# A change to a kernel

A Trainium2 kernel in raw Bass. Each change is traced through the code before it is run; then its result is given, and at the end why.

## The inputs

The reference program's inputs, by name, type and shape:

~~~text
x: float32 [6250, 256]
src: int32 [106250]
dst: int32 [106250]
edge_attr_128: float32 [106250, 128]
edge_weight1: float32 [106250, 1]
node_vec1: float32 [6250, 1]
node_vec1_n2: float32 [6250, 1]
L0_gnn_W1: float32 [256, 512]
L0_gnn_b1: float32 [512]
L0_gnn_g1: float32 [512]
L0_gnn_bt1: float32 [512]
L0_gnn_W2: float32 [512, 256]
L0_gnn_b2: float32 [256]
L0_gnn_g2: float32 [256]
L0_gnn_bt2: float32 [256]
L0_gnn_eps_gin: float32 []
L1_gnn_Wq: float32 [256, 256]
L1_gnn_bq: float32 [256]
L1_gnn_Wk: float32 [256, 256]
L1_gnn_bk: float32 [256]
L1_gnn_Wv: float32 [256, 256]
L1_gnn_bv: float32 [256]
L1_gnn_Wo: float32 [256, 256]
L1_gnn_bo: float32 [256]
L2_gnn_z_in: float32 [512, 256]
L2_gnn_z_out: float32 [512, 256]
L2_gnn_W_cent: float32 [1, 256]
L2_gnn_b_cent: float32 [256]
L2_gnn_W_vor: float32 [1, 256]
L2_gnn_b_vor: float32 [256]
L2_gnn_W_sum: float32 [128, 256]
L2_gnn_b_sum: float32 [256]
L3_gnn_W_in: float32 [256, 256]
L3_gnn_b_in: float32 [256]
L3_gnn_W_out: float32 [256, 256]
L3_gnn_b_out: float32 [256]
L3_gnn_W_ih: float32 [768, 512]
L3_gnn_b_ih: float32 [768]
L3_gnn_W_hh: float32 [768, 256]
L3_gnn_b_hh: float32 [768]
~~~

## The kernel

This version passes the check below. Parts that the changes do not touch are left out, as marked.

~~~python
import numpy as np
import concourse.bass as bass
from concourse import mybir
from contextlib import ExitStack
F32 = mybir.dt.float32
BF16 = mybir.dt.bfloat16
I32 = mybir.dt.int32
ALU = mybir.AluOpType
ACT = mybir.ActivationFunctionType
AX = mybir.AxisListType
P = 128
N, D, E, EA = 6250, 256, 106250, 128
# ... lines 13 to 16 left out
NW = -(-N // P)
NPAD = NW * P
TAIL = N - (NW - 1) * P
NC = -(-E // P) + 1
U = 16
IT = -(-(NC - 1 + NW - 1) // U)
STEPS = IT * U
# ... lines 24 to 28 left out
GROUPS = P // HEADS
# ... lines 30 to 46 left out
class Kit:
    pass
def sbuf(nc, ctx, name, shape, dt=F32):
# ... lines 50 to 53 left out
    def take(self, shape, dt=F32):
        words = int(np.prod(shape[1:])) * (2 if dt == BF16 else 4)
        words = -(-words // 4)
        part = self.region[0:shape[0], self.at:self.at + words]
# ... lines 58 to 66 left out
def psum(nc, ctx, name, shape, dt=F32):
    return ctx.enter_context(nc.psum_tensor(name, shape, dt))
def sems(nc, k, *names):
    new = [nc.alloc_semaphore(n) for n in names]
    k.stage_sems += new
    return new
def end_stage(nc, k):
    nc.clear_and_free_semaphores(k.stage_sems)
    k.stage_sems = []
    nc.all_engine_barrier()
# ... lines 77 to 86 left out
        room = Arena(k.big[:, :])
# ... lines 88 to 92 left out
        count = room.take([NW - 1, 1])
# ... lines 94 to 116 left out
        block = ctx.enter_context(nc.Block())
        @block.sync
        def _(sp):
            sp.dma_start(last_i[:, :], dst_rows[:, P - 1:P].rearrange("c o -> o c"),
                         allow_slow_non_contiguous=True).then_inc(s_last, 16)
            sp.dma_start(k.X, x_rows.rearrange("(w p) d -> p w d", p=P)).then_inc(s_x, 16)
            sp.dma_start(k.src_p, k.src_rows).then_inc(s_x, 16)
            sp.wait_ge(s_rel, 3 * RT)
            sp.dma_start(k.key_row[P:].rearrange("(t p e) -> p t e", p=P, e=P), key_f[:, :, :]).then_inc(s_rows, 16)
            sp.dma_start(k.key_row[P - 1:P].rearrange("(a b) -> a b", a=1), low_key[:, :]).then_inc(s_rows, 16)
            sp.wait_ge(s_rows, 32)
            sp.wait_ge(s_x, 32)
# ... lines 129 to 220 left out
    room = k.binning
    bin_i = room.take([P, NC], I32)
    bin_f = room.take([P, NC])
    count = room.take([NW, 2, NC // 2])
# ... lines 225 to 238 left out
    work = Kit()
    def sync(sp, s_sum):
        sp.wait_ge(s_fill, 3)
        for q in range(BIN_OCTS):
            sp.wait_ge(s_sum, q * OCT + 1)
            sp.dma_start(k.bin_rows[q * OCT * P:(q + 1) * OCT * P, :].rearrange("(p r) d -> p (r d)", p=P),
                         fill.rearrange("p r d -> p (r d)")).then_inc(s_filled, 16)
        sp.wait_ge(s_filled, 16 * BIN_OCTS)
# ... lines 247 to 274 left out
        def step(s):
            if COUNT_AT + 2 <= s < COUNT_AT + 2 + 4 * OCTS and s % 4 == 2:
                count_bins((s - COUNT_AT - 2) // 4)
            if s == LINE_AT + 8:
                first_chunks()
            if s == LINE_AT + 16:
                windows()
            if PLACE_AT + 2 <= s < PLACE_AT + 2 + 4 * OCTS and s % 4 == 2:
                rank((s - PLACE_AT - 2) // 4)
# ... lines 284 to 338 left out
        def step(s):
            if COUNT_AT <= s < COUNT_AT + 4 * OCTS and s % 4 == 0:
                mark(0, (s - COUNT_AT) // 4)
            if s - LINE_AT in lines:
                lines[s - LINE_AT]()
            if PLACE_AT <= s < PLACE_AT + 4 * OCTS and s % 4 == 0:
                mark(1, (s - PLACE_AT) // 4)
            if PLACE_AT + 5 <= s < PLACE_AT + 5 + 4 * OCTS and s % 4 == 1:
                place((s - PLACE_AT - 5) // 4)
# ... lines 348 to 351 left out
        part = bin_i
# ... lines 353 to 361 left out
    work.sync, work.tensor, work.vector, work.finish = sync, tensor, vector, finish
# ... lines 363 to 366 left out
        room = Arena(k.side)
# ... lines 368 to 370 left out
        s_zero, s_hot, s_sum, s_acc = sems(nc, k, *(f"l0_{n}" for n in ("zero", "hot", "sum", "acc")))
        s_row, row0 = k.s_row, k.rows_before
        k.rows_before += 16 * IT
        work = bin_positions(nc, k, ctx, room)
        block = ctx.enter_context(nc.Block())
        @block.gpsimd
        def _(pool):
            for s in range(STEPS):
                u = s % U
                if u % QUAD == 0 and s >= U:
                    pool.wait_ge(s_sum, s + QUAD - U)
                pool.indirect_dma_start(ring[:, u, 0:D], None, table, bass.IndirectOffsetOnAxis(
                    ap=k.idx[:, s:s + 1], axis=0)).then_inc(s_row[u], 16)
        @block.sync
        def _(sp):
            work.sync(sp, s_sum)
        @block.tensor
        def _(pe):
            beside = work.tensor(pe)
            pe.wait_ge(s_zero, 1)
            for s in range(STEPS):
                u = s % U
                pe.wait_ge(s_row[u], row0 + 16 * (s // U + 1))
                pe.wait_ge(s_hot, s + 1)
                if s >= 4:
                    pe.wait_ge(s_acc, s - 3)
                pe.matmul(sums[u % 4][:, 0:width], onehot[:, u % HALF, :], ring[:, u, 0:width],
                          start=True, stop=True).then_inc(s_sum, 1)
                beside(s)
# ... lines 400 to 423 left out
def node_window(w):
    return bass.ds(w * D, D)
# ... lines 426 to 435 left out
    for turn in range(0, (NW - 1 - lead) // PLACES):
        for part in range(PLACES):
# ... lines 438 to 441 left out
def early(w, n):
    return isinstance(w, int) and w < n
# ... lines 444 to 485 left out
def gin_mlp(nc, k, a):
    with ExitStack() as ctx:
        g = Kit()
        room = Arena(k.side)
# ... lines 490 to 499 left out
        part = room.take([P, 2, D])
# ... lines 501 to 511 left out
        gates = room.take([P, 4, D])
# ... lines 513 to 523 left out
        s_line, s_gate, s_both = sems(nc, k, "ng_line", "ng_gate", "ng_both")
        s_sent = sems(nc, k, "ng_sent0", "ng_sent1")
        combine, turn, copy_turned, hidden, s_t = gin_front(nc, k, g, "gina", s_stat)
        with nc.Block() as block:
            @block.sync
            def _(sp):
# ... lines 530 to 532 left out
                for n, name in enumerate(("L0_gnn_b1", "L0_gnn_g1", "L0_gnn_bt1")):
                    sp.dma_start(cols[:, n, :], a[name].rearrange("o (c p) -> p (o c)", p=P),
                                 allow_slow_non_contiguous=True).then_inc(s_w, 16)
# ... lines 536 to 549 left out
            def _(pool):
                def add_gates(w, slot, nodes):
                    pool.wait_ge(s_gate, w + 1)
                    if not early(w, 2):
                        pool.wait_ge(s_sent[slot], (w - slot) * 8)
                    pool.tensor_tensor(both[:, slot, :], gates[:, slot * 2, :], gates[:, slot * 2 + 1, :],
                                       ALU.add).then_inc(s_both, 1)
                over_windows(pool, (add_gates, 0))
            @block.vector
            def _(dve):
# ... lines 560 to 564 left out
                def measure(w, slot, nodes):
                    dve.wait_ge(s_t, w + 3)
                    for m in range(4):
                        ins = dve.bn_stats(stats[:, m, bass.ds(w * 6, 6)], g.tps[slot][:, m * P:m * P + nodes])
# ... lines 569 to 592 left out
            def _(pe):
                turn_z, hidden_t = turn(pe), hidden(pe)
                pe.wait_ge(s_w, 16 * 15)
                over_windows(pe, (turn_z, 0), (hidden_t, 1))
            @block.scalar
            def _(act):
                def gate(w, slot, nodes):
                    act.wait_ge(s_line, w * 2 + 2)
                    act.activation(gates[:, slot * 2:slot * 2 + 2, :], gates[:, slot * 2:slot * 2 + 2, :],
                                   ACT.Sigmoid).then_inc(s_gate, 1)
                over_windows(act, (gate, 2), (copy_turned(act), 0))
                act.wait_ge(s_norm1, 4)
                act.activation(root1[:, :], moments[:, :, 1], ACT.Sqrt, bias=k.eps[:, 0:1]).then_inc(s_root, 1)
        combine, turn, copy_turned, hidden, s_t = gin_front(nc, k, g, "ginb", s_act1)
        with nc.Block() as block:
            @block.gpsimd
            def _(pool):
                pool.memset(total[:, :], 0.0).then_inc(s_tot, 2)
                def column_sums(w, slot, nodes):
                    pool.wait_ge(s_usq, w + 1)
                    pool.wait_ge(s_tot, w * 2 + 2)
                    pool.sem_inc(s_tick, 1)
                    pool.tensor_tensor(total[0:nodes, 0:D], total[0:nodes, 0:D], k.acc[0:nodes, sum_window(w)],
                                       ALU.add).then_inc(s_tot, 1)
                    pool.tensor_tensor(total[0:nodes, D:2 * D], total[0:nodes, D:2 * D], squares[0:nodes, slot, :],
                                       ALU.add).then_inc(s_tot, 1)
                over_windows(pool, (column_sums, 4))
# ... lines 620 to 651 left out
            def _(act):
                act.sem_inc(s_act1, 2)
                def activate(w, slot, nodes):
                    act.wait_ge(s_t, w + 3)
                    act.wait_ge(s_x, w + 1)
                    for m in range(4):
                        ins = act.activation(act1[:, slot, m * P:(m + 1) * P], g.tps[slot][:, m * P:(m + 1) * P],
# ... lines 659 to 670 left out
            def _(pe):
                pe.sem_inc(s_x, 2)
                turn_z, hidden_t = turn(pe), hidden(pe)
                def product(w, slot, nodes):
                    pe.wait_ge(s_act1, w + 3)
                    pe.wait_ge(s_u, w + 1)
                    for m in range(4):
                        ins = pe.matmul(ups[slot][:, 0:D], act1[:, slot, m * P:(m + 1) * P], w2[:, m, :],
# ... lines 679 to 686 left out
def gin_close_and_project(nc, k, a):
    with ExitStack() as ctx:
        room = Arena(k.sims[:, 2 * D:])
# ... lines 690 to 693 left out
        turned = room.take([P, 2, D])
        kv = room.take([P, 2, 2 * D])
        part = room.take([P, 2, D])
# ... lines 697 to 701 left out
        s_w, s_part, s_res, s_mom, s_root, s_inv, s_new, s_kept, s_zps, s_zt, s_qkv, s_kv, s_tick = sems(
# ... lines 703 to 705 left out
        block = ctx.enter_context(nc.Block())
        @block.sync
        def _(sp):
            sp.dma_start(wq[:, :, :], a["wq_t"].rearrange("(c p) m -> p c m", p=P)).then_inc(s_w, 16)
            sp.dma_start(wkv[:, :, 0:D], a["wk_t"].rearrange("(c p) m -> p c m", p=P)).then_inc(s_w, 16)
            sp.dma_start(wkv[:, :, D:], a["wv_t"].rearrange("(c p) m -> p c m", p=P)).then_inc(s_w, 16)
            for n, name in enumerate(("L1_gnn_bq", "L1_gnn_bk", "L1_gnn_bv")):
                sp.dma_start(bias[:, n * D:(n + 1) * D], a[name].to_broadcast([P, D])).then_inc(s_w, 16)
            def send(w, slot, nodes):
                sp.wait_ge(s_kv, w + 1)
                sp.dma_start(k.kv_rows[bass.ds(w * P, P), :], kv[:, slot, :]).then_inc(s_out[slot], 16)
            over_windows(sp, (send, 0))
            sp.wait_ge(s_out[0], 16 * (NW + 1) // 2)
            sp.wait_ge(s_out[1], 16 * (NW // 2))
# ... lines 720 to 749 left out
        def _(pool):
            def norm(w, slot, nodes):
                here = part[:, slot, :]
                pool.wait_ge(s_new, w + 1)
                pool.sem_inc(s_tick, 1)
                pool.tensor_tensor(here, k.acc[:, sum_window(w)], k.norm2[:, 0:D], ALU.mult).then_inc(s_part, 1)
                pool.wait_ge(s_part, w * 2 + 1)
                pool.tensor_tensor(here, here, k.norm2[:, D:2 * D], ALU.add).then_inc(s_part, 1)
            over_windows(pool, (norm, 0))
        @block.tensor
        def _(pe):
# ... lines 761 to 763 left out
            def turn(w, slot, nodes):
                pe.wait_ge(s_new, w + 3)
                pe.wait_ge(s_zt, w + 1)
                for c in range(2):
                    ins = pe.transpose(zps[slot][:, c * P:(c + 1) * P], new[:, slot, c * P:(c + 1) * P], k.ident[:, :])
                ins.then_inc(s_zps, 1)
            def project(w, slot, nodes):
# ... lines 771 to 778 left out
                for c in range(2):
                    ins = pe.matmul(kps[slot][:, :], turned[:, slot, c * P:(c + 1) * P], wkv[:, c, :], start=(c == 0),
# ... lines 781 to 798 left out
def edge_scores(nc, k):
    with ExitStack() as ctx:
        room = Arena(k.acc)
# ... lines 802 to 813 left out
        block = ctx.enter_context(nc.Block())
        @block.gpsimd
        def _(pool):
            for s in range(STEPS):
                u = s % U
                if u % QUAD == 0:
                    pool.wait_ge(s_prod, s + QUAD)
                    pool.wait_ge(s_stored, s + QUAD)
                pool.indirect_dma_start(ring[:, u, :], None, k.kv_rows, bass.IndirectOffsetOnAxis(
                    ap=k.idx[:, s:s + 1], axis=0)).then_inc(s_row[u], 16)
# ... lines 824 to 839 left out
        def _(pe):
            def turn(it, u):
# ... lines 842 to 857 left out
        def _(act):
            act.sem_inc(s_hot, 4)
            for it in range(0, IT):
                for u in range(U):
                    act.wait_ge(s_turn, it * U + (HALF + u + 1))
                    act.wait_ge(s_q, it * U + (u + 1))
                    act.copy(onehot[:, u % 4, :], tps[u % 4][:, 0:P]).then_inc(s_hot, 1)
# ... lines 865 to 900 left out
        pool.indirect_dma_start(k.bin_rows, bass.IndirectOffsetOnAxis(ap=k.place[:, c:c + 1], axis=0),
                                k.staging[:, g % 2, j, :], None).then_inc(k.s_spread[g % 2], 16)
def softmax_weights(nc, k):
    T = 5
    STEPS_OF_SCAN = 9
    with ExitStack() as ctx:
        room = Arena(k.big[:, 0:NW * AW + NW * D - 2 * OCT * ER])
# ... lines 908 to 921 left out
        s_key, s_mask, s_stage, s_turn, s_in, s_c, s_edge, s_row, s_col, s_back, s_bturn, s_out = sems(
# ... lines 923 to 929 left out
        block = ctx.enter_context(nc.Block())
        @block.gpsimd
        def _(pool):
            for g in range(EARLY_OCTS):
                spread_oct(pool, k, g)
        @block.sync
        def _(sp):
            sp.dma_start(one, keys(0)).then_inc(s_key, 16)
            sp.dma_start(two, keys(-1)).then_inc(s_key, 16)
            for g in range(EARLY_OCTS // 2):
                load_oct(sp, k, g)
            sp.wait_ge(s_c, STEPS_OF_SCAN)
            sp.dma_start(three, keys(0)).then_inc(s_key, 16)
            sp.dma_start(two, keys(1)).then_inc(s_key, 16)
            for g in range(EARLY_OCTS // 2, EARLY_OCTS + 2):
                load_oct(sp, k, g)
# ... lines 946 to 962 left out
        def _(pe):
            pe.sem_inc(s_turn, T)
            def turn(base):
# ... lines 966 to 981 left out
        def _(dve):
# ... lines 983 to 999 left out
            def scan(n, out, key, near, data, lead, tail, done):
# ... lines 1001 to 1025 left out
                to, of = (slice(1, GROUPS), slice(0, GROUPS - 1)) if n == 0 else (slice(0, GROUPS - 1), slice(1, GROUPS))
# ... lines 1027 to 1047 left out
def weighted_sums(nc, k):
    with ExitStack() as ctx:
        room = Arena(k.side[:, 0:NW * D - 2 * OCT * ER])
# ... lines 1051 to 1054 left out
        s_hot, s_weight, s_side, s_sum, s_acc, s_zero = sems(
            nc, k, *(f"ws_{n}" for n in ("hot", "weight", "side", "sum", "acc", "zero")))
        s_v = sems(nc, k, *(f"ws_v{q}" for q in range(U // 2)))
        block = ctx.enter_context(nc.Block())
        @block.sync
        def _(sp):
            for s in range(0, STEPS, 2):
                u = s % U
                if s >= U:
                    sp.wait_ge(s_weight, s + 2 - U)
                sp.dma_start(ring[:, u:u + 2, :], k.v_edge[s * P:(s + 2) * P, :].rearrange(
                    "(s p) d -> p s d", p=P)).then_inc(s_v[u // 2], 16)
        @block.scalar
        def _(act):
            for s in range(STEPS):
                if s >= 4:
                    act.wait_ge(s_sum, s - 3)
                act.copy(weighted[:, s % 4, D:], k.sims[:, s * HEADS:(s + 1) * HEADS]).then_inc(s_side, 1)
                g = EARLY_OCTS + 2 + s // 10
                if s % 10 == 9 and g < OCTS:
                    load_oct(act, k, g)
        @block.gpsimd
        def _(pool):
            for g in range(EARLY_OCTS, OCTS):
                spread_oct(pool, k, g)
            for n in range(2):
                pool.wait_ge(k.s_spread[n], 16 * OCT * OCTS // 2)
        @block.tensor
        def _(pe):
            for s in range(STEPS):
                pe.wait_ge(s_weight, s + 1)
                pe.wait_ge(s_side, s + 1)
                pe.wait_ge(s_hot, s + 1)
                if s >= 4:
                    pe.wait_ge(s_acc, s - 3)
                pe.matmul(sums[s % 4][:, 0:AW], onehot[:, s % HALF, :], weighted[:, s % 4, :],
                          start=True, stop=True).then_inc(s_sum, 1)
# ... lines 1092 to 1126 left out
def attr_sums(nc, k):
    RING = 3
    with ExitStack() as ctx:
        room = Arena(k.sims)
# ... lines 1131 to 1134 left out
        s_one, s_src, s_rel, s_hot, s_sum, s_acc, s_zero = sems(
# ... lines 1136 to 1138 left out
        block = ctx.enter_context(nc.Block())
        @block.sync
        def _(sp):
            for q in range(BIN_OCTS):
                if q >= RING:
                    sp.wait_ge(s_sum, (q - RING + 1) * OCT)
                    sp.wait_ge(s_src, 2 * (q - RING + 1))
                sp.dma_start(ring[:, q % RING, :, 0:ER], k.bin_rows[q * OCT * P:(q + 1) * OCT * P, :].rearrange(
                    "(p r) d -> p r d", p=P)).then_inc(s_in[q % RING], 16)
        @block.tensor
        def _(pe):
            pe.wait_ge(s_one, 1)
            for s in range(STEPS):
                q, r = s // OCT, s % OCT
                if r == 0:
                    pe.wait_ge(s_in[q % RING], 16 * (q // RING + 1))
                pe.wait_ge(s_hot, s + 1)
                if s >= 4:
                    pe.wait_ge(s_acc, s - 3)
                pe.matmul(sums[s % 4][:, 0:EW], onehot[:, s % HALF, :], ring[:, q % RING, r, 2:2 + EW],
                          start=True, stop=True).then_inc(s_sum, 1)
        @block.vector
        def _(dve):
# ... lines 1162 to 1173 left out
            def add(s, win):
                dve.wait_ge(s_sum, s + 1)
                if s:
                    dve.wait_ge(s_acc, s)
                here = acc[:, bass.ds(win * EW, EW)]
                dve.tensor_tensor(here, sums[s % 4][:, 0:EW], here, ALU.add).then_inc(s_acc, 1)
# ... lines 1180 to 1192 left out
def attend_close(nc, k, a):
    S = 4
    with ExitStack() as ctx:
        room = Arena(k.sims)
        wo = room.take([P, 2, D])
# ... lines 1198 to 1204 stand in the diff
        stats = room.take([P, S * 2 * 9])
        gates = room.take([P, S, D])
        sets = Arena(k.side[:, NW * EW:])
        attr = k.attr_acc.rearrange("p w d -> p (w d)")
        z = sets.take([P, S * 2, D])
        b_sum = sets.take([P, D])
        agg = sets.take([P, S, D])
        agg_t = room.take([P, S, D])
        part = sets.take([P, S, D])
        tps = [psum(nc, ctx, f"ac_t{i}", [P, 512]) for i in range(2)]
        ops = [psum(nc, ctx, f"ac_o{i}", [P, 512]) for i in range(2)]
        sps = [psum(nc, ctx, f"ac_s{i}", [P, 512]) for i in range(2)]
        pps = [psum(nc, ctx, f"ac_p{i}", [P, 512]) for i in range(2)]
        x = k.X.rearrange("p w d -> p (w d)")
        s_w, s_share, s_agg, s_turn, s_turned, s_out, s_part, s_mom1, s_mom2, s_root1, s_root2, s_inv1, s_inv2, s_two, \
# ... lines 1220 to 1227 stand in the diff
        over = lambda engine, *stages: over_windows(engine, *stages, slots=S)
        turns = lambda w, slot, per: (w - slot) * (16 * per // S)
        moments = lambda slot, n: stats[:, (slot * 2 + n) * 9:(slot * 2 + n) * 9 + 9]
        @block.sync
        def _(sp):
            sp.dma_start(wo[:, :, :], a["wo_t"].rearrange("(c p) m -> p c m", p=P)).then_inc(s_w, 16)
            sp.dma_start(bo[:, :], a["L1_gnn_bo"]).then_inc(s_w, 16)
            sp.dma_start(w_sum, a["L2_gnn_W_sum"]).then_inc(s_w, 16)
            sp.dma_start(b_sum, a["L2_gnn_b_sum"].to_broadcast([P, D])).then_inc(s_w, 16)
            def load(w, slot, nodes):
                if not early(w, S):
                    sp.wait_ge(s_proj, w - (S - 1))
                sp.dma_start(gates[:, slot, :], k.node_gates[bass.ds(w * P, P), :]).then_inc(s_gate[slot], 16)
            def send(w, slot, nodes):
                sp.wait_ge(s_new, w + 1)
                sp.dma_start(k.x3_rows[bass.ds(w * P, P), :], x[:, node_window(w)]).then_inc(s_sent, 16)
            over(sp, (load, 0), (send, 6))
            sp.wait_ge(s_sent, 16 * NW)
        @block.gpsimd
        def _(pool):
            def fetch(w, slot, nodes):
                pool.wait_ge(s_index, 2)
                if not early(w, S):
                    pool.wait_ge(s_proj, w - (S - 1))
                pool.sem_inc(s_tick, 1)
                for n, table in enumerate((a["L2_gnn_z_in"], a["L2_gnn_z_out"])):
                    pool.indirect_dma_start(z[:, slot * 2 + n, :], None, table, bass.IndirectOffsetOnAxis(
                        ap=index[:, n, w:w + 1], axis=0)).then_inc(k.s_z[slot], 16)
            def add_fetched(w, slot, nodes):
                here = z[:, slot * 2, :]
# ... lines 1258 to 1264 stand in the diff
        @block.tensor
        def _(pe):
            pe.wait_ge(s_w, 16 * 4)
            def turn(w, slot, nodes):
                pe.wait_ge(s_agg, w + 1)
                if not early(w, 2):
                    pe.wait_ge(s_turned, w - 1)
                for c in range(2):
                    ins = pe.transpose(tps[slot % 2][:, c * P:(c + 1) * P], agg[:, slot, c * P:(c + 1) * P], k.ident[:, :])
                ins.then_inc(s_turn, 1)
            def project(w, slot, nodes):
                pe.wait_ge(s_turned, w + 1)
                if not early(w, 2):
                    pe.wait_ge(s_part, (w - 2) * 2 + 1)
                for c in range(2):
                    pe.matmul(ops[slot % 2][:, 0:D], agg_t[:, slot, c * P:(c + 1) * P], wo[:, c, :], start=(c == 0), stop=False)
                pe.matmul(ops[slot % 2][:, 0:D], k.ones[0:1, :], bo[:, :], start=False, stop=True).then_inc(s_out, 1)
            def turn_banks(w, slot, nodes):
                if not early(w, 2):
                    pe.wait_ge(s_bturned, w - 1)
# ... lines 1285 to 1297 stand in the diff
        def _(act):
            def copy_turned(w, slot, nodes):
                act.wait_ge(s_turn, w + 1)
                if not early(w, S):
                    act.wait_ge(s_out, w - (S - 1))
                act.copy(agg_t[:, slot, :], tps[slot % 2][:, 0:D]).then_inc(s_turned, 1)
                act.wait_ge(s_bturn, w + 1)
                if not early(w, S):
                    act.wait_ge(s_proj, w - (S - 1))
                act.copy(sum_t[:, slot, :], sps[slot % 2][:, 0:P]).then_inc(s_bturned, 1)
# ... lines 1308 to 1315 left out
            over(act, (second_root, 3), (first_root, 2), (copy_turned, 0))
        @block.vector
        def _(dve):
            dve.tensor_scalar(share[:, :, :], k.acc.rearrange("p (w d) -> p w d", d=AW)[:, :, D:], 0.5, None,
                              ALU.max).then_inc(s_share, 1)
            dve.tensor_scalar(quarter[:, :], k.eps[:, :], 0.25, None, ALU.mult).then_inc(s_share, 1)
            dve.wait_ge(s_share, 2)
            dve.reciprocal(share[:, :, :], share[:, :, :]).then_inc(s_share, 1)
            dve.tensor_copy(k.count_out[:, :], k.attr_acc[:, :, EA]).then_inc(s_count, 1)
            dve.tensor_scalar(index[:, 0, :], k.count_in[:, :], float(DEGMAX), None, ALU.min).then_inc(s_index, 1)
            dve.wait_ge(s_count, 1)
# ... lines 1327 to 1337 stand in the diff
                shares = share.rearrange("p w h -> p (w h)")[:, bass.ds(w * HEADS, HEADS)]
                dve.tensor_tensor(agg[:, slot, :].rearrange("p (h d) -> p h d", h=HEADS),
                                  k.acc[:, sum_window(w)].rearrange("p (h d) -> p h d", h=HEADS),
                                  shares.unsqueeze(2).to_broadcast([P, HEADS, HD]), ALU.mult).then_inc(s_agg, 1)
            def add(w, slot, nodes):
                dve.wait_ge(s_out, w + 1)
                dve.tensor_tensor(part[:, slot, :], ops[slot % 2][:, 0:D], x[:, node_window(w)], ALU.add).then_inc(s_part, 1)
            def measure_first(w, slot, nodes):
                dve.wait_ge(s_part, w * 2 + 1)
                dve.sem_inc(k.s_hold, 1)
                dve.bn_stats(moments(slot, 0)[:, 0:6], part[:, slot, :]).then_inc(s_part, 1)
# ... lines 1349 to 1352 left out
            def first_inverse(w, slot, nodes):
                st = moments(slot, 0)
                dve.wait_ge(s_root1, w + 1)
                dve.reciprocal(st[:, 8:9], st[:, 8:9]).then_inc(s_inv1, 1)
            def twice(w, slot, nodes):
                here, st = part[:, slot, :], moments(slot, 0)
                dve.wait_ge(s_inv1, w + 1)
                dve.tensor_scalar(here, here, st[:, 6:7], st[:, 8:9], ALU.subtract, ALU.mult).then_inc(s_two, 1)
            def add_terms(w, slot, nodes):
                here = part[:, slot, :]
                dve.wait_ge(s_two, w * 2 + 1)
                dve.wait_ge(s_proj, w + 1)
                dve.tensor_tensor(here, here, pps[slot % 2][:, 0:D], ALU.add).then_inc(s_term, 1)
            def measure_second(w, slot, nodes):
                dve.wait_ge(s_term, w + 1)
                dve.sem_inc(k.s_hold, 1)
                dve.bn_stats(moments(slot, 1)[:, 0:6], part[:, slot, :]).then_inc(s_two, 1)
# ... lines 1370 to 1373 left out
            def second_inverse(w, slot, nodes):
                st = moments(slot, 1)
                dve.wait_ge(s_root2, w + 1)
                dve.reciprocal(st[:, 8:9], st[:, 8:9]).then_inc(s_inv2, 1)
            def close(w, slot, nodes):
                st = moments(slot, 1)
# ... lines 1380 to 1389 stand in the diff
    w.hidden = room.take([P, 2, H3])
    w.ways = room.take([P, 4, H3])
    w.ways_bias = room.take([P, 2, H3])
# ... lines 1393 to 1449 stand in the diff
    state = room.take([P, 2, D])
    turned = room.take([P, 4 * P])
    gates = room.take([P, 4 * D])
    bias = room.take([P, 4 * D])
    bias_hh = room.take([P, 2 * D])
    tps = psum(nc, ctx, "gp_t", [P, 512])
    gps = [psum(nc, ctx, f"gp_g{i}", [P, 512]) for i in range(2)]
    s_b, s_bias, s_rows, s_turn, s_turned, s_mm, s_gate, s_out = sems(
        nc, k, *(f"gp_{n}" for n in ("b", "bias", "rows", "turn", "turned", "mm", "gate", "out")))
    s_state = sems(nc, k, "gp_state0", "gp_state1")
    work = Kit()
    def sync(sp):
        sp.dma_start(bias[:, 0:H3], k.gate_bias[0].to_broadcast([P, H3])).then_inc(s_b, 16)
        sp.dma_start(bias[:, H3:], k.gate_bias[1][:, 2 * D:].to_broadcast([P, D])).then_inc(s_b, 16)
        sp.dma_start(bias_hh[:, :], k.gate_bias[1][:, 0:2 * D].to_broadcast([P, 2 * D])).then_inc(s_b, 16)
        for it in range(NW + 1):
# ... lines 1466 to 1469 left out
            if it:
                sp.wait_ge(s_gate, it * 6)
                sp.dma_start(k.gate_rows[(it - 1) * P:it * P, :], gates).then_inc(s_out, 16)
        sp.wait_ge(s_out, 16 * NW)
    half, last = slice(0, 2 * D), slice(2 * D, H3)
    def vector(dve):
# ... lines 1476 to 1478 left out
        def bias_of(it, way, part, before):
            dve.wait_ge(s_gate, it * 6 + before)
            dve.scalar_tensor_tensor(out=gates[:, part], in0=w.ways_bias[:, way, part],
                                     scalar=w.met[:, way, it:it + 1], in1=gates[:, part], op0=ALU.mult,
                                     op1=ALU.add).then_inc(s_gate, 1)
        def step(it, u):
            if u == 10:
                dve.wait_ge(s_mm, it * 2 + 1)
                if it:
                    dve.wait_ge(s_out, it * 16)
                dve.tensor_tensor(gates[:, half], gps[0][:, :], bias[:, half], ALU.add).then_inc(s_gate, 1)
            if u in (11, 12):
                bias_of(it, u - 11, half, u - 10)
            if u == 14:
                dve.wait_ge(s_mm, it * 2 + 2)
                dve.tensor_tensor(gates[:, 2 * D:], gps[1][:, :], bias[:, 2 * D:], ALU.add).then_inc(s_gate, 1)
# ... lines 1495 to 1497 left out
        return step
    def tensor(pe):
        def step(it, u):
            if u == 4:
# ... lines 1502 to 1505 left out
                for n in range(4):
                    left = rows if n < 2 else state[:, it % 2, :]
                    ins = pe.transpose(tps[:, n * P:(n + 1) * P], left[:, n % 2 * P:(n % 2 + 1) * P], k.ident[:, :])
                ins.then_inc(s_turn, 1)
            if 6 <= u < 14:
                bank, c = (u - 6) // 4, (u - 6) % 4
                left = turned[:, c * P:(c + 1) * P]
                right = w.ways[:, 2 + c, :] if c < 2 else w.hidden[:, c - 2, :]
                if c == 0:
                    pe.wait_ge(s_turned, it + 1)
                    if it:
                        pe.wait_ge(s_gate, it * 6 - (5 if bank == 0 else 2))
                if bank == 0:
                    ins = pe.matmul(gps[0][:, :], left, right[:, 0:2 * D], start=(c == 0), stop=(c == 3))
                else:
                    at = 0 if c < 2 else D
                    ins = pe.matmul(gps[1][:, at:at + D], left, right[:, 2 * D:], start=(c % 2 == 0), stop=(c % 2 == 1))
# ... lines 1523 to 1529 stand in the diff
                act.wait_ge(s_turn, it)
                act.sem_inc(k.s_hold, 1)
            act.activation(rows, k.acc[:, sum_window(it)], ACT.Copy, scale=w.share[:, 1, it:it + 1]).then_inc(s_rows, 1)
            act.wait_ge(s_turn, it + 1)
# ... lines 1534 to 1542 stand in the diff
        onehot = room.take([P, HALF, P])
        sums = [psum(nc, ctx, f"l3_sums{i}", [P, 512]) for i in range(4)]
# ... lines 1545 to 1551 stand in the diff
        def _(pool):
            for t in range(2 * STEPS):
                u, s = t % U, t % STEPS
                index = k.idx2 if t < STEPS else k.idx
                if u % QUAD == 0 and t >= U:
                    pool.wait_ge(s_sum, t + QUAD - U)
                pool.indirect_dma_start(ring[:, u, :], None, k.x3_rows, bass.IndirectOffsetOnAxis(
# ... lines 1559 to 1570 stand in the diff
                pe.wait_ge(s_row[u], row0 + 16 * (t // U + 1))
                pe.wait_ge(s_hot, t + 1)
                if t >= 4:
# ... lines 1574 to 1579 stand in the diff
        def _(dve):
            def hot(t):
                node = (k.rel2 if t < STEPS else k.dst)[:, t % STEPS:t % STEPS + QUAD]
                if t >= HALF:
                    dve.wait_ge(s_sum, t + QUAD - HALF)
                compare(dve, k, onehot[:, t % HALF:t % HALF + QUAD, :], None, node).then_inc(s_hot, QUAD)
            def add(t, win):
                here = k.acc[:, bass.ds(win * AW, D)] if t < STEPS else inward[:, bass.ds(win * D, D)]
                dve.wait_ge(s_sum, t + 1)
                if t:
                    dve.wait_ge(s_acc, t)
# ... lines 1591 to 1603 stand in the diff
                    hot(t + QUAD)
                add(t, win[u])
                if 0 <= it < NW:
                    beside(it, u)
def gru_close(nc, k, a):
    w = k.gate
    S = 4
    GROUP = 4
    with ExitStack() as ctx:
        room = Arena(k.side)
# ... lines 1614 to 1616 left out
        gates = room.take([P, S, 4 * D])
        part = room.take([P, S, D])
# ... lines 1619 to 1622 left out
        tps = [psum(nc, ctx, f"gr_t{i}", [P, 512]) for i in range(2)]
        gps = [psum(nc, ctx, f"gr_g{i}", [P, 2 * 512]) for i in range(2)]
        inward = k.X.rearrange("p w d -> p (w d)")
        x = k.big[:, 0:NW * D]
        s_mean, s_turn, s_turned, s_mm, s_gate, s_cand, s_tanh, s_new, s_mom, s_kept, s_root, s_inv, s_done, \
            s_out = sems(nc, k, *(f"gr_{n}" for n in (
                "mean", "turn", "turned", "mm", "gate", "cand", "tanh", "new", "mom", "kept", "root", "inv",
                "done", "out")))
        s_in = sems(nc, k, *(f"gr_in{i}" for i in range(S)))
        block = ctx.enter_context(nc.Block())
        over = lambda engine, *stages: over_windows(engine, *stages, slots=S)
        turns = lambda w_, slot: (w_ - slot) * (32 // S)
        @block.sync
        def _(sp):
            def load(w_, slot, nodes):
                if not early(w_, S):
                    sp.wait_ge(s_mom, w_ - (S - 1))
                sp.dma_start(gates[:, slot, :],
                             k.gate_rows[bass.ds(w_ * P, P), :]).then_inc(s_in[slot], 16)
# ... lines 1642 to 1651 left out
        def _(pe):
            def turn(w_, slot, nodes):
# ... lines 1654 to 1656 left out
                for c in range(2):
                    ins = pe.transpose(tps[slot % 2][:, c * P:(c + 1) * P], mean[:, slot, c * P:(c + 1) * P], k.ident[:, :])
                ins.then_inc(s_turn, 1)
            def products(w_, slot, nodes):
                pe.wait_ge(s_turned, w_ + 1)
                for lo, hi, used, count in ((0, 2 * D, s_gate, 1), (2 * D, H3, s_cand, 3)):
# ... lines 1663 to 1665 left out
                    for c in range(2):
                        ins = pe.matmul(out, mean_t[:, slot, c * P:(c + 1) * P], w.ways[:, c, lo:hi], start=(c == 0),
                                        stop=(c == 1 and lo > 0))
                    if lo == 0:
                        pe.wait_ge(s_in[slot], turns(w_, slot) + 32)
                        ins = pe.matmul(out, k.ident[:, :], gates[:, slot, lo:hi], start=False, stop=True)
# ... lines 1672 to 1732 left out
def build(nc, k, a):
    with ExitStack() as ctx:
        k.ctx = ctx
# ... lines 1736 to 1746 left out
        k.X = k.xs[:, :, :]
        k.big = sbuf(nc, ctx, "big", [P, NW * AW + NW * D])
        k.acc = k.big[:, 0:NW * AW]
        k.side = k.big[:, NW * AW:NW * AW + NW * D]
        k.sims = sbuf(nc, ctx, "sims", [P, STEPS * HEADS])[:, :]
        k.dst = sbuf(nc, ctx, "dst_tab", [P, ROWS])
        k.count_in = sbuf(nc, ctx, "count_in", [P, NW])
        k.count_out = sbuf(nc, ctx, "count_out", [P, NW])
# ... lines 1755 to 1761 left out
        k.binning = Arena(k.sims)
# ... lines 1763 to 1765 left out
        k.attr_acc = k.side[:, 0:NW * EW].rearrange("p (w d) -> p w d", d=EW)
        k.ident = sbuf(nc, ctx, "ident", [P, P])
# ... lines 1768 to 1774 left out
        k.s_row = [nc.alloc_semaphore(f"s_row{u}") for u in range(U)]
# ... lines 1776 to 1780 left out
        end_stage(nc, k)
        first_gather(nc, k, a["x"])
        end_stage(nc, k)
        gin_mlp(nc, k, a)
        end_stage(nc, k)
        gin_close_and_project(nc, k, a)
        end_stage(nc, k)
        edge_scores(nc, k)
        end_stage(nc, k)
        softmax_weights(nc, k)
        end_stage(nc, k)
        weighted_sums(nc, k)
        end_stage(nc, k)
        attr_sums(nc, k)
# ... lines 1795 to 1803 stand in the diff
def padded(rows, shape, fill):
    out = np.full(shape, fill, rows.dtype)
    out.reshape((-1,) + rows.shape[1:])[:rows.shape[0]] = rows
    return out
def kernel(**inputs):
# ... lines 1809 to 1830 left out
    for name in ("in", "out"):
        lay[f"L3_gnn_W_{name}"] = host[f"L3_gnn_W_{name}"]
        lay[f"L3_gnn_b_{name}"] = host[f"L3_gnn_b_{name}"].reshape(-1, 1)
    for name in ("ih", "hh"):
        lay[f"w_{name}_t"] = np.ascontiguousarray(host[f"L3_gnn_W_{name}"].T)
# ... lines 1836 to 1845 left out
~~~

## The check

Each version is built for the chip and then run in the instruction-level simulator with its race detector on. The run must end, and the outputs must be finite and agree with the reference within bounds. A version can fail by a data race, a semaphore race, a deadlock, NaN or inf, wrong values, a read of memory that it has not written, or a refusal by the build. The simulator fills memory that was never written with NaN and refuses most reads of bytes that still belong to an earlier tile.

## Change 1, to the kernel above

~~~diff
--- before.py
+++ after.py
@@ -1198,7 +1198,6 @@
         w_sum = room.take([P, D])
         bo = room.take([1, D])
         sum_t = room.take([P, S, P])
-        degree = room.take([P, S, P])
         index = room.take([P, 2, NW], I32)
         quarter = room.take([P, 1])
         share = room.take([P, NW, HEADS])
@@ -1220,8 +1219,8 @@
             s_new, s_sent = sems(nc, k, *(f"ac_{n}" for n in (
                 "w", "share", "agg", "turn", "turned", "out", "part", "mom1", "mom2", "root1", "root2", "inv1", "inv2",
                 "two", "new", "sent")))
-        s_count, s_index, s_diag, s_bturn, s_bturned, s_proj, s_term, s_tick, s_fetched = sems(
-            nc, k, *(f"nt_{n}" for n in ("count", "index", "diag", "turn", "turned", "proj", "term", "tick",
+        s_count, s_index, s_bturn, s_bturned, s_proj, s_term, s_tick, s_fetched = sems(
+            nc, k, *(f"nt_{n}" for n in ("count", "index", "turn", "turned", "proj", "term", "tick",
                                          "fetched")))
         s_gate = sems(nc, k, *(f"nt_gate{i}" for i in range(S)))
         block = ctx.enter_context(nc.Block())
@@ -1258,7 +1257,7 @@
                 pool.wait_ge(k.s_z[slot], turns(w, slot, 2) + 32)
                 pool.sem_inc(s_tick, 1)
                 pool.tensor_tensor(here, here, z[:, slot * 2 + 1, :], ALU.add).then_inc(s_fetched, 1)
-                pool.wait_ge(s_gate[slot], turns(w, slot, 1) + 16)
+                pool.wait_ge(s_count, w + 2)
                 pool.wait_ge(s_fetched, w * 2 + 1)
                 pool.tensor_tensor(here, here, gates[:, slot, :], ALU.add).then_inc(s_fetched, 1)
             over(pool, (fetch, 0), (add_fetched, 1))
@@ -1285,13 +1284,11 @@
                 pe.transpose(sps[slot % 2][:, 0:P], attr[:, w * EW:w * EW + EA], k.ident[:, :]).then_inc(s_bturn, 1)
             def project_sums(w, slot, nodes):
                 pe.wait_ge(s_bturned, w + 1)
-                pe.wait_ge(s_diag, w + 1)
                 pe.wait_ge(s_fetched, w * 2 + 2)
                 if not early(w, 2):
                     pe.wait_ge(s_term, w - 1)
                 out = pps[slot % 2][:, 0:D]
                 pe.matmul(out, sum_t[:, slot, :], w_sum[:, :], start=True, stop=False)
-                pe.matmul(out, degree[:, slot, :], b_sum, start=False, stop=False)
                 pe.matmul(out, k.ident[:, :], z[:, slot * 2, :], start=False, stop=True).then_inc(s_proj, 1)
             over(pe, (turn, 0), (project, 1), (turn_banks, 0), (project_sums, 2))
         @block.scalar
@@ -1327,11 +1324,6 @@
             dve.tensor_scalar(index[:, 1, :], k.count_out[:, :], float(DEGMAX), None, ALU.min).then_inc(s_index, 1)
             dve.wait_ge(s_share, 3)
             dve.wait_ge(s_w, 16 * 4)
-            def count(w, slot, nodes):
-                if not early(w, S):
-                    dve.wait_ge(s_proj, w - (S - 1))
-                dve.tensor_scalar(degree[:, slot, :], k.ident[:, :], k.count_out[:, bass.ds(w, 1)], None,
-                                  ALU.mult).then_inc(s_diag, 1)
             def divide(w, slot, nodes):
                 if not early(w, S):
                     dve.wait_ge(s_turn, w - (S - 1))
@@ -1380,10 +1372,12 @@
                 dve.wait_ge(s_inv2, w + 1)
                 dve.tensor_scalar(x[:, node_window(w)], part[:, slot, :], st[:, 6:7], st[:, 8:9], ALU.subtract,
                                   ALU.mult).then_inc(s_new, 1)
-            over(dve, (count, 0), (first_inverse, 3), (divide, 0), (twice, 3), (add, 2), (add_terms, 3),
+            over(dve, (first_inverse, 3), (divide, 0), (twice, 3), (add, 2), (add_terms, 3),
                  (measure_first, 2), (second_inverse, 4), (measure_second, 3), (first_moments, 2), (close, 4),
                  (second_moments, 3))
 H3 = 3 * D
+FOLD_AT = 36
+CLEAR_TURN = IT - NW
 def gate_weights(k):
     w = Kit()
     room = Arena(k.sims)
@@ -1393,57 +1387,66 @@
     w.share = room.take([P, 2, NW])
     w.met = room.take([P, 2, NW])
     return w
-def fold_weights(nc, k, a):
-    w = k.gate = gate_weights(k)
-    with ExitStack() as ctx:
-        room = Arena(k.side)
-        w_ih = room.take([P, 4, H3])
-        w_dir = room.take([P, 4, D])
-        b_dir = room.take([P, 4])
-        b_wide = room.take([P, 4, P])
-        fps = [psum(nc, ctx, f"fw_{i}", [P, 2, 512]) for i in range(3)]
-        s_w, s_wide, s_mm, s_read, s_share = sems(nc, k, "fw_w", "fw_wide", "fw_mm", "fw_read", "fw_share")
-        block = ctx.enter_context(nc.Block())
-        jobs = [(way, part) for way in range(2) for part in range(3)]
-        @block.sync
-        def _(sp):
-            sp.dma_start(w_ih[:, :, :], a["w_ih_t"].rearrange("(c p) m -> p c m", p=P)).then_inc(s_w, 16)
-            for n, name in enumerate(("in", "out")):
-                sp.dma_start(w_dir[:, 2 * n:2 * n + 2, :],
-                             a[f"L3_gnn_W_{name}"].rearrange("(c p) m -> p c m", p=P)).then_inc(s_w, 16)
-                sp.dma_start(b_dir[:, 2 * n:2 * n + 2], a[f"L3_gnn_b_{name}"].rearrange("(c p) o -> p (c o)", p=P),
-                             allow_slow_non_contiguous=True).then_inc(s_w, 16)
-            sp.dma_start(w.hidden[:, :, :], a["w_hh_t"].rearrange("(c p) m -> p c m", p=P)).then_inc(s_w, 16)
-            sp.wait_ge(s_w, 16 * 6)
-        @block.tensor
-        def _(pe):
-            pe.wait_ge(s_w, 16 * 6)
-            pe.wait_ge(s_wide, 4)
-            for n, (way, part) in enumerate(jobs):
-                if n >= 3:
-                    pe.wait_ge(s_read, n - 2)
-                for lo, hi in ((0, 2 * D), (2 * D, H3)):
-                    for c in range(2):
-                        left = b_wide[:, way * 2 + c, :] if part == 2 else w_dir[:, way * 2 + c, part * P:(part + 1) * P]
-                        ins = pe.matmul(fps[n % 3][:, lo // (2 * D), 0:hi - lo], left, w_ih[:, way * 2 + c, lo:hi],
-                                        start=(c == 0), stop=(c == 1))
+def fold_weights(nc, k, a, gps):
+    w = k.gate
+    room = Arena(k.X.rearrange("p w d -> p (w d)"))
+    w_ih = room.take([P, 4, H3])
+    w_dir = room.take([P, 4, D])
+    b_dir = room.take([P, 4])
+    b_wide = room.take([P, 4, P])
+    s_w, s_wide, s_mm, s_read, s_share = sems(nc, k, "fw_w", "fw_wide", "fw_mm", "fw_read", "fw_share")
+    jobs = [(way, part) for way in range(2) for part in range(3)]
+    work = Kit()
+    def sync(sp):
+        sp.dma_start(w_ih[:, :, :], a["w_ih_t"].rearrange("(c p) m -> p c m", p=P)).then_inc(s_w, 16)
+        for n, name in enumerate(("in", "out")):
+            sp.dma_start(w_dir[:, 2 * n:2 * n + 2, :],
+                         a[f"L3_gnn_W_{name}"].rearrange("(c p) m -> p c m", p=P)).then_inc(s_w, 16)
+            sp.dma_start(b_dir[:, 2 * n:2 * n + 2], a[f"L3_gnn_b_{name}"].rearrange("(c p) o -> p (c o)", p=P),
+                         allow_slow_non_contiguous=True).then_inc(s_w, 16)
+        sp.dma_start(w.hidden[:, :, :], a["w_hh_t"].rearrange("(c p) m -> p c m", p=P)).then_inc(s_w, 16)
+    def tensor(pe):
+        def step(t):
+            n, part_of = (t - FOLD_AT) // 8, (t - FOLD_AT) % 8
+            if not 0 <= n < len(jobs) or part_of >= 4:
+                return
+            way, part = jobs[n]
+            h, c = part_of // 2, part_of % 2
+            lo, hi = ((0, 2 * D), (2 * D, H3))[h]
+            if n == 0 and part_of == 0:
+                pe.wait_ge(s_w, 16 * 6)
+                pe.wait_ge(s_wide, 4)
+            if c == 0 and n:
+                pe.wait_ge(s_read, 2 * n - 1 + h)
+            left = b_wide[:, way * 2 + c, :] if part == 2 else w_dir[:, way * 2 + c, part * P:(part + 1) * P]
+            ins = pe.matmul(gps[h][:, 0:hi - lo], left, w_ih[:, way * 2 + c, lo:hi], start=(c == 0), stop=(c == 1))
+            if c == 1:
                 ins.then_inc(s_mm, 1)
-        @block.scalar
-        def _(act):
-            for n, (way, part) in enumerate(jobs):
-                act.wait_ge(s_mm, n + 1)
-                to = w.ways_bias[:, way, :] if part == 2 else w.ways[:, way * 2 + part, :]
-                act.copy(to, fps[n % 3][:, :, :].rearrange("p b d -> p (b d)")[:, 0:H3]).then_inc(s_read, 1)
-        @block.vector
-        def _(dve):
-            dve.wait_ge(s_w, 16 * 6)
-            for n in range(4):
+        return step
+    def scalar(act):
+        for n, (way, part) in enumerate(jobs):
+            to = w.ways_bias[:, way, :] if part == 2 else w.ways[:, way * 2 + part, :]
+            for h, (lo, hi) in enumerate(((0, 2 * D), (2 * D, H3))):
+                act.wait_ge(s_mm, 2 * n + 1 + h)
+                act.copy(to[:, lo:hi], gps[h][:, 0:hi - lo]).then_inc(s_read, 1)
+    def vector(dve):
+        def step(t):
+            n = t - FOLD_AT + 8
+            if n == 0:
+                dve.wait_ge(s_w, 16 * 6)
+            if 0 <= n < 4:
                 dve.tensor_scalar(b_wide[:, n, :], k.ones[:, :], b_dir[:, n:n + 1], None, ALU.mult).then_inc(s_wide, 1)
-            for n, count in enumerate((k.count_in, k.count_out)):
-                dve.tensor_scalar(w.met[:, n, :], count[:, :], 1.0, None, ALU.min)
-                dve.tensor_scalar(w.share[:, n, :], count[:, :], 1.0, None, ALU.max).then_inc(s_share, 1)
-            dve.wait_ge(s_share, 2)
-            dve.reciprocal(w.share[:, :, :], w.share[:, :, :])
+            if n in (4, 5):
+                count = (k.count_in, k.count_out)[n - 4]
+                dve.tensor_scalar(w.met[:, n - 4, :], count[:, :], 1.0, None, ALU.min)
+                dve.tensor_scalar(w.share[:, n - 4, :], count[:, :], 1.0, None, ALU.max).then_inc(s_share, 1)
+            if n == 6:
+                dve.wait_ge(s_share, 2)
+                dve.reciprocal(w.share[:, :, :], w.share[:, :, :]).then_inc(s_share, 1)
+        return step
+    work.sync, work.tensor, work.scalar, work.vector = sync, tensor, scalar, vector
+    work.s_share, work.s_read = s_share, s_read
+    return work
 def gate_parts(nc, k, ctx, room):
     w = k.gate
     rows = room.take([P, D])
@@ -1523,7 +1526,8 @@
                 if c == 3:
                     ins.then_inc(s_mm, 1)
         return step
-    def scalar(act, s_acc):
+    def scalar(act, s_acc, s_share):
+        act.wait_ge(s_share, 3)
         act.wait_ge(s_acc, STEPS)
         for it in range(NW):
             if it:
@@ -1534,9 +1538,9 @@
             if it:
                 act.wait_ge(s_mm, it * 2)
             act.copy(turned, tps[:, :]).then_inc(s_turned, 1)
-    work.sync, work.vector, work.tensor, work.scalar = sync, vector, tensor, scalar
+    work.sync, work.vector, work.tensor, work.scalar, work.gps = sync, vector, tensor, scalar, gps
     return work
-def last_gathers(nc, k):
+def last_gathers(nc, k, a):
     with ExitStack() as ctx:
         room = Arena(k.side)
         ring = room.take([P, U, D])
@@ -1545,7 +1549,9 @@
         s_hot, s_sum, s_acc, s_clear = sems(nc, k, *(f"l3_{n}" for n in ("hot", "sum", "acc", "clear")))
         s_row, row0 = k.s_row, k.rows_before
         k.rows_before += 2 * 16 * IT
+        k.gate = gate_weights(k)
         work = gate_parts(nc, k, ctx, room)
+        fold = fold_weights(nc, k, a, work.gps)
         inward = k.X.rearrange("p w d -> p (w d)")
         block = ctx.enter_context(nc.Block())
         @block.gpsimd
@@ -1559,12 +1565,15 @@
                     ap=index[:, s:s + 1], axis=0)).then_inc(s_row[u], 16)
         @block.sync
         def _(sp):
+            fold.sync(sp)
             work.sync(sp)
         @block.scalar
         def _(act):
-            work.scalar(act, s_acc)
+            fold.scalar(act)
+            work.scalar(act, s_acc, fold.s_share)
         @block.tensor
         def _(pe):
+            fold_beside = fold.tensor(pe)
             beside = work.tensor(pe)
             for t in range(2 * STEPS):
                 u, it = t % U, (t - STEPS) // U
@@ -1574,6 +1583,7 @@
                     pe.wait_ge(s_acc, t - 3)
                 pe.matmul(sums[u % 4][:, 0:D], onehot[:, u % HALF, :], ring[:, u, :],
                           start=True, stop=True).then_inc(s_sum, 1)
+                fold_beside(t)
                 if 0 <= it < NW:
                     beside(it, u)
         @block.vector
@@ -1591,13 +1601,17 @@
                 dve.tensor_tensor(here, sums[t % 4][:, 0:D], here, ALU.add).then_inc(s_acc, 1)
             hot(0)
             dve.memset(k.acc[:, :], 0.0)
+            fold_beside = fold.vector(dve)
             beside = work.vector(dve)
             for t in range(2 * STEPS):
                 u, it = t % U, (t - STEPS) // U
                 if u == 0:
                     win = load_steps(nc, dve, k.bin_win if t < STEPS else k.win, t % STEPS // U, NW - 1)
-                if u == 3 and t // U < NW:
-                    dve.memset(inward[:, node_window(t // U)], 0.0).then_inc(s_clear, 1)
+                if u == 3 and CLEAR_TURN <= t // U < IT:
+                    if t // U == CLEAR_TURN:
+                        dve.wait_ge(fold.s_read, 12)
+                    dve.memset(inward[:, node_window(t // U - CLEAR_TURN)], 0.0).then_inc(s_clear, 1)
+                fold_beside(t)
                 if t == STEPS:
                     dve.wait_ge(s_clear, NW)
                 if u % QUAD == 0 and t + QUAD < 2 * STEPS:
@@ -1795,9 +1809,7 @@
         end_stage(nc, k)
         attend_close(nc, k, a)
         end_stage(nc, k)
-        fold_weights(nc, k, a)
-        end_stage(nc, k)
-        last_gathers(nc, k)
+        last_gathers(nc, k, a)
         end_stage(nc, k)
         gru_close(nc, k, a)
         end_stage(nc, k)
~~~

### Trace

**1. The hunks in order.**
- Hunk 1: `degree` (`[P, S, P]`, 512 words per partition) leaves `room` in `attend_close`.
- Hunk 2: semaphore `s_diag` goes; `s_count` and the others stay.
- Hunk 3: in Pool's `add_fetched`, the wait on `s_gate[slot]` becomes `pool.wait_ge(s_count, w + 2)`.
- Hunk 4: `project_sums` loses its `s_diag` wait and the `degree`×`b_sum` matmul.
- Hunks 5 and 6: DVE's `count` is removed, with its entry in `over`; `FOLD_AT = 36` and `CLEAR_TURN = IT - NW` appear.
- Hunk 7: `fold_weights` becomes a set of step functions with buffers in `k.X` and PSUM in `gps`.
- Hunk 8: `gate_parts` waits for `s_share` 3 and exports `gps`.
- Hunks 9 to 12: `last_gathers` calls the fold on SP, ACT, PE and DVE, and shifts the clears of `inward`.
- Hunk 13: `build` drops the separate fold stage.

**2. Constants.** N = 6250 gives NW = 49. E = 106250 gives 831 chunks, so NC = 832. IT = ceil((831 + 48) / 16) = 55 and STEPS = 880. CLEAR_TURN = 6. S = 4 in `attend_close`.

**3. Removal of `degree` and `s_diag`.** Every printed use of `degree` sat in `count` and `project_sums`, and both uses are deleted. `s_diag` was waited on only in `project_sums` and incremented only in `count`. The names array loses "diag" in step with the tuple: eight names on the left, eight strings on the right. The unpacking holds.

**4. The PSUM group in `project_sums`.** The group is now `sum_t`×`w_sum` with `start=True, stop=False`, then identity×`z` with `start=False, stop=True`. The first clears the written bits of its bank and the second accumulates, so the group stays well formed. The term count×`b_sum` no longer enters `pps` here. Does anything else add it? `b_sum` is still loaded by SP with `.then_inc(s_w, 16)`, but no printed line reads it any more. That is kept as a possible value fault.

**5. The new wait in `add_fetched`.** What raises `s_count`? The printed increment is `dve.tensor_copy(k.count_out[:, :], k.attr_acc[:, :, EA]).then_inc(s_count, 1)`, run once before the DVE window loop. DVE itself then needs only `dve.wait_ge(s_count, 1)`. The name is created inside `attend_close`, so only that stage can raise this handle.

**6. Search for a second producer, engine by engine.**
- SP: `load` increments `s_gate[slot]`, `send` increments `s_sent`, and the weight loads increment `s_w`.
- Pool: `s_tick`, `k.s_z[slot]`, `s_fetched`.
- PE: `s_turn`, `s_out`, `s_bturn`, `s_proj`.
- ACT: `copy_turned` increments `s_turned` and `s_bturned`; `first_root` and `second_root` are in unprinted lines 1308 to 1315.
- DVE: `divide` gives `s_agg`, `add` gives `s_part`, `measure_first` gives `s_part`, `first_inverse` gives `s_inv1`, `twice` gives `s_two`, `add_terms` gives `s_term`, `measure_second` gives `s_two`, `second_inverse` gives `s_inv2`, `close` gives `s_new`.
- The two moments functions are in the unprinted lines 1349 to 1352 and 1370 to 1373.

The unprinted lines are unchanged. Even a producer there would sit downstream: `first_root` and the moments work on the statistics of `part`, and the second set follows `add_terms`, which itself waits for `s_proj`. The diff adds no function to DVE's `over` that would raise `s_count` per window. In the printed lines the value stops at 1.

**7. First window by hand.** At w = 0 `fetch` issues its gathers, and `add_fetched` waits for `k.s_z[0]` and runs the first add, which raises `s_fetched` to 1. Pool then meets `wait_ge(s_count, 0 + 2)`. The semaphore holds 1. Pool stops there, before `wait_ge(s_fetched, 1)` and before the add of `gates`.

**8. What follows from the stop.** PE's `project_sums` at w = 0 needs `s_fetched >= 0 * 2 + 2`, but the value stays 1, so `s_proj` stays 0. DVE's `add_terms` needs `s_proj >= 1` and blocks. `close` therefore never raises `s_new`. SP's `load` for w = 4 waits for `s_proj >= 1`, and SP's `send` waits for `s_new >= 1`. Could any of these free Pool? None of them leads to an increment of `s_count`. A middle window, w = 24, would need 26, and w = 48 would need 50; neither is approached.

**9. The lost order on `gates`.** The removed wait was Pool's only direct guard that the DMA into `gates[:, slot, :]` had landed, and no printed line now waits for `s_gate`. Would this be met as a race first? The add that reads `gates` stands behind the wait of step 7, in Pool's own queue, so it never issues.

**10. The fold: space and lifetime.** `k.X` holds NW*D = 12544 words per partition. The fold takes 3072 + 1024 + 4 + 512 = 4612. `x3_rows` has been sent to DRAM and the stage ended before `last_gathers`, and its gathers read DRAM. PSUM is four `sums`, one `tps` and two `gps` banks, seven of eight. No refusal arises from this.

**11. The fold: order.** DVE writes `b_wide` at t = 28 to 31, and PE starts jobs at t = 36 behind `s_wide >= 4` and `s_w >= 96`. Job 0 uses `gps[0]` and `gps[1]`. Job 1 waits for `s_read` 1 then 2, and job 5 for 9 then 10, matching ACT's two copies per job. The last product is at t = 36 + 40 + 3 = 79. The clears begin at t = 6*16 + 3 = 99 behind `s_read >= 12`, and turns 6 to 54 make 49 of them, matching `s_clear >= NW`. The gate matmuls reuse `gps` only from t = 886, long after DVE has passed `s_read >= 12` and fed later `s_hot` values to PE. ACT's `s_share >= 3` is met by steps n = 4, 5 and 6.

**12. Weighing.** The earliest and certain fault is in `attend_close`, a stage before `last_gathers`: a wait for 2 on a semaphore whose printed increments total 1. It holds on every schedule. The missing `b_sum` term and the unguarded `gates` read would matter only if Pool got past that wait. The fold rewrite looks sound. The forecast is a hang of Pool at window 0, with PE, DVE and SP stuck behind it.

Verdict before the run: it deadlocks (chance of passing: 3 in 100).

### Result

The version deadlocked.

~~~text
DeadlockException: Deadlock detected!
simulate(): machine quiescent with 20 timeline(s) still parked — deadlock:
  Core 0: PL is stuck at I-94640 (EventSemaphore, just before kernel.py:1262): nt_count (Sem141) is 1 and must be >= 2. Everything found on this core that adds to it has run; DVE I-96620 (TensorCopy, kernel.py:1321) is the last in program order.
  Core 0: ACT is 
~~~

## Trying a fix

Steps 5 to 8 found the hang: nt_count (Sem141) stays at 1 while PL must see 2; its last writer is DVE I-96620. Step 4's missing `b_sum` term points to the absent per-window producer: DVE must add it into `gates` and raise `s_count`. The ACT line is cut.

~~~diff
--- before.py
+++ after.py
@@ -1325,4 +1325,8 @@
             dve.wait_ge(s_share, 3)
             dve.wait_ge(s_w, 16 * 4)
+            def count(w, slot, nodes):
+                dve.wait_ge(s_gate[slot], turns(w, slot, 1) + 16)
+                dve.scalar_tensor_tensor(out=gates[:, slot, :], in0=b_sum, scalar=k.count_out[:, bass.ds(w, 1)],
+                                         in1=gates[:, slot, :], op0=ALU.mult, op1=ALU.add).then_inc(s_count, 1)
             def divide(w, slot, nodes):
                 if not early(w, S):
@@ -1373,5 +1377,5 @@
                 dve.tensor_scalar(x[:, node_window(w)], part[:, slot, :], st[:, 6:7], st[:, 8:9], ALU.subtract,
                                   ALU.mult).then_inc(s_new, 1)
-            over(dve, (first_inverse, 3), (divide, 0), (twice, 3), (add, 2), (add_terms, 3),
+            over(dve, (count, 0), (first_inverse, 3), (divide, 0), (twice, 3), (add, 2), (add_terms, 3),
                  (measure_first, 2), (second_inverse, 4), (measure_second, 3), (first_moments, 2), (close, 4),
                  (second_moments, 3))
~~~

One increment per window after the initial one makes `s_count` reach w + 2, and DVE's gate wait orders the load before the sum. Pool's wait and `s_proj` protect the slot from the load four windows later. The operation restores count times `b_sum`, without `degree` or its matmul. The new risk is a fault in the later fold, which this run has not reached; it looks small. Chance of passing: 88 in 100.

The patched version passed the check.

The patch cures the fault: the per-window producer exists, the `b_sum` term is back, and the load into `gates` is ordered before Pool's add through DVE. The run also reached the fold and found nothing there, though no run tested those hunks alone, and the patched version was not run on a chip. Nothing of the change is given up: `degree`, its matmul and the separate fold stage stay out.

## Why change 1 failed

A wait must not exceed the total of the increments that can reach its semaphore; the rule comes from the code and the message. Before the change Pool waited on `s_gate[slot]`, which a DMA raises for every window, and `count` fed only `s_diag`. A chip would hang too, since the Trainium skill's page on debugging hangs names unsatisfiable semaphore waits as a cause (not run).

The trace in hindsight. The verdict was right; steps 5 to 7 decided it.

Step 1 miscounts: "Hunk 13: `build` drops" is the fourteenth of fourteen hunks; "Hunks 9 to 12" should run to 13, and the `gps` export lies in the ninth, not "Hunk 8".

Step 6 goes wrong in "Even a producer there would sit downstream": by the printed waits, `add` needs only `s_out`, and `measure_first` only `s_part`, so the first-moments path is not shown to pass through `s_proj`. What the left-out lines hold was a guess; the message settles that nothing further adds to the semaphore.

The doubts of steps 4 and 9, the missing `b_sum` term and the lost `s_gate` order, were sound, and `count` in the patched version closes both. Step 12 treats them as separate from the hang, but all three come from the one missing producer.

To carry over. When a change moves a wait to another semaphore or raises its count, add up the increments that can arrive without that wait having passed, for the first window and then for each later one; where a per-window producer is deleted in the same change, check that a new one is both defined and listed in the engine's loop.
